# A change to a kernel

A Trainium2 kernel in raw Bass. Each change is traced through the code before it is run; then its result is given, and at the end why.

## The inputs

From the reference program:

~~~python
kernel_name = 'mk_xattn_ffn_d2_seqx_r4_2d5f15'
~~~

The reference program's inputs, by name, type and shape:

~~~text
x: float32 [8, 112, 1024]
ctx_4096: float32 [8, 375, 1024]
mask_BxSxS2_ff0: float32 [8, 112, 375]
L0_xattn_Wq: float32 [1024, 1024]
L0_xattn_bq: float32 [1024]
L0_xattn_Wk: float32 [1024, 1024]
L0_xattn_bk: float32 [1024]
L0_ffn_A: float32 [4, 16, 1024]
L0_ffn_B: float32 [4, 1024, 16]
L0_ffn_Wr: float32 [4, 1024]
L1_xattn_wq: float32 [1024, 4096]
L1_xattn_wk: float32 [1024, 1024]
L1_xattn_wv: float32 [1024, 1024]
L1_xattn_wo: float32 [4096, 1024]
L1_ffn_route_w: float32 [8, 1024]
L1_ffn_A: float32 [8, 16, 1024]
L1_ffn_Bw: float32 [8, 1024, 16]
~~~

## The kernel

This version passes the check below. Parts that the changes do not touch are left out, as marked.

~~~python
import math
from contextlib import ExitStack
import concourse.bass as bass
from concourse import mybir
F32 = mybir.dt.float32
F32R = mybir.dt.float32r
ALU = mybir.AluOpType
ACT = mybir.ActivationFunctionType
AX = mybir.AxisListType.X
P = 128
# ... lines 11 to 17 stand in the diff
QUAD = HALF // SEQ
GROUPS, PER_GROUP = 8, 4
# ... lines 20 to 30 left out
def f32(ap):
    return ap.bitcast(F32)
# ... lines 33 to 41 left out
class NormBuffers:
    def __init__(self, sb, name, slots):
# ... lines 44 to 47 left out
        self.xn = sb(f"{name}_xn", [SEQ, slots, DIM])
# ... lines 49 to 63 left out
def norm_turn(pe, s, buf, n, k, banks, ident):
# ... lines 65 to 93 left out
        self.inv = sb(f"{name}_inv", [SEQ, 1])
# ... lines 95 to 97 left out
def lora_gates(dve, s, buf, n, mid, tri, top, softmax):
# ... lines 99 to 101 left out
    first = e * RANK
# ... lines 103 to 117 left out
    if softmax:
# ... lines 119 to 126 left out
        dve.reciprocal(buf.inv[:, :], buf.tot[:, :]).then_inc(s.chain, 1)
        dve.wait_ge(s.chain, base + 11)
        dve.tensor_scalar(buf.gate[:, :], buf.exs[:, :], buf.inv[:, 0:1], L0_SCALE,
# ... lines 130 to 143 left out
def lora_turn(pe, s, buf, n, bank, ident, passed):
    pe.wait_ge(s.gated, 2 * n + 2)
    take_waits(pe, passed)
    pe.transpose(bank[0:buf.e * RANK, 0:SEQ], buf.mw[:, :], ident[0:SEQ, 0:SEQ]).then_inc(s.turned, 1)
# ... lines 148 to 152 left out
def split_product(pe, out, stationary, moving, first, last):
    for i, (a, b) in enumerate(PASSES):
        mm = pe.matmul(out, stationary[a], moving[b], start=(first and i == 0),
                       stop=(last and i == 2))
    return mm
# ... lines 158 to 164 stand in the diff
        def sb(name, shape, dt=F32, ctx=outer):
            return ctx.enter_context(nc.sbuf_tensor(name, shape, dt))
        def sem(name, ctx=outer):
            return ctx.enter_context(nc.semaphore(name))
        banks = [outer.enter_context(nc.psum_tensor(f"bank{i}", [P, 512], F32)) for i in range(8)]
        k = Shared()
        k.x, k.ctx_nat, k.ctx_t, k.mask, k.ident_in, k.out = x, ctx_nat, ctx_t, mask, ident_in, out
# ... lines 172 to 175 left out
        k.kt_dram, k.v_dram, k.q_dram, k.x2_dram = kt_dram, v_dram, q_dram, x2_dram
        k.banks, k.passed, k.sem = banks, sem("passed"), sem
        k.ident, k.minus_half = sb("ident", [P, P]), sb("minus_half", [SEQ, 1])
        with ExitStack() as heads, ExitStack() as layer0:
            k.qp = sb("qp_then_xn3", [P, CH, TOK], ctx=layer0)
            k.qb = sb("q_dot_bk", [1, TOK], ctx=layer0)
            share_operands(nc, k, layer0)
            query_phase(nc, k)
            with ExitStack() as context, nc.Block() as block:
                keep, keep_pair, _ = buffers_of(nc, context)
                k.w_rest = keep_pair("w_rest", [P, CH - 2, DIM])
                k.k_rotated = keep("k_rotated_sb", [P, 4, KEYS_EVEN])
# ... lines 188 to 213 left out
        self.v_stored = [sem(f"c_v_stored{i}") for i in range(2)]
        self.x_out = [sem(f"c_x_out{i}") for i in range(2)]
# ... lines 216 to 222 stand in the diff
    k.qp_split = [x[:, slot:slot + CH * SEQ].rearrange("p (c t) -> p c t", c=CH) for x in both]
    k.qb_split = [x[0:1, slot + CH * SEQ:slot + (CH + 1) * SEQ] for x in both]
# ... lines 225 to 231 stand in the diff
    act.activation(k.ctx_ring[0][slot][:, 2 * j:2 * j + 2, :], k.c_raw[:, j % 2], ACT.Copy).then_inc(done, 1)
def split_ctx_low(pool, k, j, slot, done):
    pool.tensor_tensor(k.ctx_ring[1][slot][:, 2 * j:2 * j + 2, :], k.c_raw[:, j % 2],
                       f32(k.ctx_ring[0][slot][:, 2 * j:2 * j + 2, :]), ALU.subtract).then_inc(done, 1)
def buffers_of(nc, ctx, side="left"):
    def sb(name, shape, dt=F32):
        return ctx.enter_context(nc.sbuf_tensor(name, shape, dt, side=side))
    def pair(name, shape):
        return [ctx.enter_context(nc.sbuf_tensor(f"{name}_{p}", shape, F32R, side=side)) for p in ("high", "low")]
    def sem(name):
        return ctx.enter_context(nc.semaphore(name))
    return sb, pair, sem
def query_phase(nc, k):
    with ExitStack() as ctx:
        sb, pair, sem = buffers_of(nc, ctx)
        bank = k.banks
        XS = 4
        x_rows = sb("b_x_rows", [SEQ, XS, DIM])
# ... lines 250 to 252 left out
        qt = pair("q0_t", [P, CH, TOK])
# ... lines 254 to 269 left out
        ones_set, half_set = sem("b_ones_set"), sem("b_half_set")
# ... lines 271 to 274 left out
        block = ctx.enter_context(nc.Block())
        @block.sync
        def _(sp):
# ... lines 278 to 281 left out
            def load_w(tiles, i, n, slot):
                sp.wait_ge(w_low, n + 1)
                sp.dma_start(raw[:, slot], tiles[i].rearrange("p c m -> p (c m)")).then_inc(w_in[slot], 16)
            load_x(0)
            load_x(1)
            sp.dma_start(k.ident[:, :], k.ident_in).then_inc(consts, 16)
# ... lines 288 to 301 left out
            for j in range(CH // 2):
                if j >= 2:
                    sp.wait_ge(c_low, j - 1)
                sp.dma_start(k.c_raw[:, j % 2], k.ctx_t[0, :, 2 * j:2 * j + 2, :]).then_inc(c_in[j % 2], 16)
# ... lines 306 to 309 left out
        def _(act):
            def weight_high(i, slot, used):
                act.wait_ge(w_in[slot], 16 * i + 16)
                act.wait_ge(acc, used)
                act.activation(k.w_first[0][:, slot], raw[:, slot], ACT.Copy).then_inc(w_high, 1)
            def rows_high(n):
                for j in range(2):
                    act.wait_ge(s1.turned, 2 * n + j + 1)
                    act.activation(xn[0][:, 4 * j:4 * j + 4, SEQ * n:SEQ * (n + 1)],
                                   bank[4 + 2 * (n % 2) + j][:, 0:HALF].rearrange("p (c t) -> p c t", c=4),
                                   ACT.Copy).then_inc(s1.evacuated, 1)
            def query_high(unit, i, t, h):
                act.wait_ge(acc, unit + 5)
                take_waits(act, k.passed)
                act.activation(qt[0][:, bass.ds(2 * i + t, 1), h * HALF:(h + 1) * HALF],
                               bank[2 * t + h][:, 0:HALF].unsqueeze(1), ACT.Identity,
                               bias=bq_sb[:, bass.ds(2 * i + t, 1)]).then_inc(q_high, 1)
# ... lines 327 to 377 left out
        def _(pool):
# ... lines 379 to 381 left out
            def weight_low(i, slot):
                pool.wait_ge(w_high, 2 * i + slot + 1)
# ... lines 384 to 407 left out
        def _(dve):
            dve.sem_inc(q_done, 4)
            dve.sem_inc(xn_low, 4)
            dve.memset(ones[:, :], 1.0).then_inc(ones_set, 1)
# ... lines 412 to 470 left out
        def _(pe):
# ... lines 472 to 476 left out
            def half_tile(unit, t, h, moving, early=False):
                pe.wait_ge(q_done, unit + (2 if (t, h) == (0, 1) else 1))
                for c in range(CH):
                    if early and c == CH - 1:
                        pe.wait_ge(q_done, 4 + 2 * CH - 1 + h)
                    mm = split_product(pe, bank[2 * t + h][:, 0:HALF], [p[:, t, c, :] for p in w],
                                       [p[:, c, h * HALF:(h + 1) * HALF] for p in moving],
                                       c == 0, c == CH - 1)
                mm.then_inc(acc, 1)
# ... lines 486 to 506 left out
            pe.wait_ge(ones_set, 1)
# ... lines 508 to 511 left out
def key_phase(nc, k, keys, chunks, block):
    with ExitStack() as ctx:
        sb, pair, _ = buffers_of(nc, ctx)
        sem = k.sem
# ... lines 516 to 532 left out
        def _(sp):
            def load_ctx(b, source, js=range(pairs)):
                for j in js:
                    sp.wait_ge(c_low, pairs * (b - 1) + j + 1)
                    sp.dma_start(k.c_raw[:, j % 2], k.ctx_t[source, :, 2 * j:2 * j + 2, :]).then_inc(
# ... lines 538 to 569 left out
            for g in range(GROUPS):
# ... lines 571 to 573 left out
                if g == 4:
                    sp.wait_ge(c_low, pairs * BATCH + 2)
                    for j in range(2):
                        sp.dma_start(k.c_raw[:, j], k.ctx_t[1, :, 2 * j:2 * j + 2, :]).then_inc(chunks.c_in[j], 16)
        @block.scalar
        def _(act):
# ... lines 580 to 584 left out
            act.activation(k.w_first[0][:, 1], k.raw[:, 1], ACT.Copy).then_inc(w_high, 1)
            for n in range(GROUPS - 2):
                act.wait_ge(w_in[n % 2], 16 * (n // 2) + 16)
                take_waits(act, k.passed)
                act.activation(k.w_rest[0][:, n], k.raw[:, n % 2], ACT.Copy).then_inc(w_high, 1)
# ... lines 590 to 593 left out
            act.activation(k.qp_split[0], k.qp[:, :, 0:SEQ], ACT.Copy).then_inc(q_high, 1)
            for c in range(CH - 1):
# ... lines 596 to 598 left out
                act.activation(weight_tile(k, c)[0], k.raw[:, c % 3], ACT.Copy).then_inc(w_high, 1)
        @block.gpsimd
        def _(pool):
            pool.sem_inc(w_low, 2)
            pool.sem_inc(c_low, 2)
            def ctx_low(b, slot, js=range(pairs)):
                for j in js:
                    pool.wait_ge(c_high, pairs * (b - 1) + j + 1)
                    split_ctx_low(pool, k, j, slot, c_low)
# ... lines 608 to 626 left out
        def _(dve):
# ... lines 628 to 632 left out
            with dve.Fori(0, BATCH // 2) as i:
                for t in range(2):
                    for g in range(GROUPS):
# ... lines 636 to 638 left out
                        rotate(dve, bank[g][:, 0:KEYS_EVEN], rope[:, 0, :], rope[:, 1, :],
# ... lines 640 to 645 left out
        def _(pe):
            pe.sem_inc(acc, 16)
            def batch(b, t):
                for g in range(GROUPS):
# ... lines 650 to 652 left out
                    for c in range(CH):
                        if g == 0 and c % 2 == 0 and not (known(b) and b == 0):
# ... lines 655 to 661 stand in the diff
            with pe.Fori(1, BATCH // 2) as i:
                batch(2 * i, 0)
                batch(2 * i + 1, 1)
def rotate(dve, product, cos, sin, straight, crossed):
    half = P // 2
    dve.tensor_tensor(straight, product, cos, ALU.mult)
    dve.tensor_tensor(crossed[0:half], product[half:P], sin[half:P], ALU.mult)
    return dve.tensor_tensor(crossed[half:P], product[0:half], sin[0:half], ALU.mult)
def layer0_phase(nc, k, keys, chunks, q1, ctx, block):
    buffers = k.layer0_only
    sb = buffers_of(nc, buffers)[0]
    sem = k.sem
    bank = k.banks
    score_bank, turn_bank, v_bank, row_banks, xn_banks = bank[0], bank[1], bank[2:4], bank[4:6], bank[6:8]
    width = L0_EXPERTS * RANK + L0_EXPERTS
    ct, cn, qp = k.ctx_ring, k.raw, k.qp_split
    wv = [weight_tile(k, c) for c in range(CH)]
    xr = sb("c_x_rows", [SEQ, 2, DIM])
# ... lines 680 to 688 stand in the diff
    aw, bw = sb("a0_sb", [P, CH, width]), sb("b0_sb", [L0_EXPERTS * RANK, DIM])
    tri = sb("tri0_sb", [SEQ, L0_EXPERTS, L0_EXPERTS])
    consts, ones_set = sem("c_consts"), sem("c_ones_set")
    c_in = chunks.c_in
    c_high, c_low = sem("c_c_high"), sem("c_c_low")
    cn_in, x_in = sem("c_cn_in"), [sem(f"c_x_in{i}") for i in range(2)]
# ... lines 695 to 699 left out
    v_read = sem("c_v_read")
# ... lines 701 to 714 left out
    def _(sp):
        def load_ctx(b, js):
            for j in js:
                sp.wait_ge(c_low, pairs * b + j + 1)
                sp.dma_start(k.c_raw[:, j % 2], k.ctx_t[b, :, 2 * j:2 * j + 2, :]).then_inc(c_in[j % 2], 16)
        def load_rows(i, t):
# ... lines 721 to 743 stand in the diff
                load_rows(i + t, 1 - t)
            for p in range(3):
# ... lines 746 to 760 left out
    def _(act):
        for s in v_stored:
            act.sem_inc(s, 16)
        act.sem_inc(v_read, 2)
        def ctx_high(b, slot, js):
            for j in js:
                act.wait_ge(c_in[j % 2], 16 * (2 * b + j // 2) + 16)
                split_ctx_high(act, k, j, slot, c_high)
        def next_x_high(js):
            for j in js:
                act.activation(k.xn3[0][0][:, 2 * j:2 * j + 2, :], k.qp[:, 2 * j:2 * j + 2, 0:HALF],
                               ACT.Copy).then_inc(x_high, 1)
        def query_high(b):
            act.activation(qp[0], k.qp[:, :, bass.ds(SEQ * b, SEQ)], ACT.Copy).then_inc(q_high, 1)
            act.activation(qb[0], k.qb[:, bass.ds(SEQ * b, SEQ)], ACT.Copy).then_inc(q_high, 1)
# ... lines 776 to 778 left out
        act.activation(qb[0], k.qb[:, 0:SEQ], ACT.Copy).then_inc(q_high, 2)
        act.wait_ge(keys.w_in[1], 16 * (GROUPS // 2 - 1 + 3))
        act.wait_ge(keys.acc, 16 + GROUPS * BATCH)
        act.activation(wv[CH - 1][0], k.raw[:, (CH - 1) % 3], ACT.Copy).then_inc(w_high, 1)
        def batch(i, t, ahead):
            b = 2 * i + t
# ... lines 785 to 791 stand in the diff
            if ahead:
                query_high(b + 1)
            read_v(0)
            if ahead:
                ctx_high(b + 1, 1 - t, (0, 1))
# ... lines 797 to 803 stand in the diff
                ctx_high(b + 1, 1 - t, (2, 3))
            else:
                next_x_high((2, 3))
            read_v(2)
            for j in range(2):
                act.wait_ge(sn.turned, 4 * b + j + 1)
                act.activation(xnt[:, 4 * j:4 * j + 4, :],
                               xn_banks[j][:, 0:HALF].rearrange("p (c t) -> p c t", c=4),
                               ACT.Copy).then_inc(sn.evacuated, 1)
            read_v(3)
            act.wait_ge(sl.chain, 11 * b + 8)
            act.activation(lora.ex[:, :], lora.lg[:, :], ACT.Exp, bias=lora.nmax[:, :]).then_inc(sl.gate_exp, 1)
            act.wait_ge(sl.turned, b + 1)
            act.activation(lora.mwt[:, :], turn_bank[0:L0_EXPERTS * RANK, 0:SEQ],
                           ACT.Copy).then_inc(sl.staged, 1)
            read_v(4)
            if not ahead:
                act.wait_ge(w_in, 16)
                for t in range(2):
                    act.wait_ge(tile_used, t + 1)
                    act.activation(k.w_first[0][:, t], k.raw[:, t], ACT.Copy).then_inc(q1.w_high, 1)
            read_v(5)
            if not ahead:
                for j in range(pairs):
                    act.activation(k.xn3[0][1][:, 2 * j:2 * j + 2, 0:HALF - SEQ],
                                   k.qp[:, 2 * j:2 * j + 2, HALF:TOK - SEQ], ACT.Copy).then_inc(x_high, 1)
            for j in range(2):
# ... lines 831 to 833 left out
                if ahead:
                    act.activation(k.qp[:, 4 * j:4 * j + 4, bass.ds(SEQ * b, SEQ)], turned,
                                   ACT.Copy).then_inc(sn.evacuated, 1)
                else:
                    act.activation(k.xn3[0][1][:, 4 * j:4 * j + 4, HALF - SEQ:HALF], turned,
                                   ACT.Copy).then_inc(x_high, 1)
        batches(act, batch)
    @block.gpsimd
    def _(pool):
# ... lines 843 to 845 left out
        def ctx_low(b, slot):
            for j in range(pairs):
                pool.wait_ge(c_high, pairs * b + j + 1)
                split_ctx_low(pool, k, j, slot, c_low)
        def query_low(b):
            pool.wait_ge(q_high, 2 * b + 1)
            pool.tensor_tensor(qp[1], k.qp[:, :, bass.ds(SEQ * b, SEQ)], f32(qp[0]),
                               ALU.subtract).then_inc(q_low, 1)
            row_low(b)
        def row_low(b):
            pool.wait_ge(q_high, 2 * b + 2)
            pool.tensor_tensor(qb[1], k.qb[:, bass.ds(SEQ * b, SEQ)], f32(qb[0]),
# ... lines 858 to 879 left out
    def _(dve):
        for s in x_out:
# ... lines 882 to 887 stand in the diff
            dve.tensor_reduce(nmax[:, :], score_bank[0:SEQ, 0:KEYS], AX, ALU.max,
                              negate=True).then_inc(maxed, 1)
            dve.wait_ge(exped, b + 1)
            dve.reciprocal(inv[:, :], total[:, :]).then_inc(inverted, 1)
            dve.wait_ge(inverted, b + 1)
            dve.wait_ge(x_in[t], 16 * i + 16)
            for h in range(2):
                dve.wait_ge(attended, 2 * b + h + 1)
                cols = slice(h * 512, (h + 1) * 512)
                dve.scalar_tensor_tensor(out=xr[:, t, cols], in0=row_banks[h][0:SEQ, :], scalar=inv[:, 0:1],
# ... lines 898 to 902 left out
            if not ahead:
                for j in range(pairs):
                    at = slice(2 * j, 2 * j + 2)
# ... lines 906 to 910 left out
            for h in range(2):
                dve.wait_ge(sl.up, 2 * b + h + 1)
                cols = slice(h * 512, (h + 1) * 512)
# ... lines 914 to 918 left out
            if not ahead:
                for j in range(pairs):
                    at = (slice(None), slice(2 * j, 2 * j + 2), slice(0, HALF - SEQ))
# ... lines 922 to 924 left out
                for j in range(2):
                    at = (slice(None), slice(4 * j, 4 * j + 4), slice(HALF - SEQ, HALF))
# ... lines 927 to 931 left out
    def _(pe):
        def batch(i, t, ahead):
            b = 2 * i + t
            def v_piece(p, beside=None):
                kt, h = divmod(p, 2)
                pe.wait_ge(v_read, 6 * b + p + 1)
# ... lines 938 to 940 left out
                for c in range(CH):
                    if p == 0 and c == CH - 1:
# ... lines 943 to 950 stand in the diff
                mm.then_inc(v_acc, 1)
            pe.wait_ge(keys.read, GROUPS * BATCH + 1)
            pe.wait_ge(q_low, 2 * b + 1)
            for c in range(CH):
# ... lines 955 to 962 stand in the diff
                               stop=(part == 1))
            mm.then_inc(scored, 1)
            v_piece(0)
# ... lines 966 to 981 stand in the diff
            norm_turn(pe, sn, ln, 2 * b, 0, xn_banks, k.ident)
            v_piece(3)
# ... lines 984 to 986 left out
            v_piece(4, lambda: lora_turn(pe, sl, lora, b, turn_bank, k.ident, k.passed))
            lora_up(pe, sl, lora, b, [r[0:SEQ, :] for r in row_banks], bw)
            v_piece(5)
            if not ahead:
                pe.sem_inc(q1.acc, 4)
                pe.wait_ge(x_low, pairs)
                for t, cs in ((0, range(CH)), (1, range(CH // 2))):
                    pe.wait_ge(q1.w_low, t + 3)
                    pe.wait_ge(sl.added, 2 * b + t + 1)
                    mm = query_products(pe, k, row_banks[t], t, 0, cs)
                    if t == 0:
                        mm.then_inc(q1.acc, 1)
            norm_turn(pe, sn, ln, 2 * b + 1, 0, xn_banks, k.ident)
        batches(pe, batch)
def query_products(pe, k, bank, t, h, cs, before=None):
    w = [x[:, :, :].rearrange("p s (c m) -> p s c m", c=CH) for x in k.w_first]
    for c in cs:
        if before:
            before(c)
        mm = split_product(pe, bank[:, 0:HALF], [x[:, t, c, :] for x in w],
                           [x[h][:, c, :] for x in k.xn3], c == 0, c == CH - 1)
    return mm
class LastHeads:
    pass
def query1_phase(nc, k, first, q1, buffers, block):
    sb, _, _ = buffers_of(nc, buffers)
    sem = k.sem
# ... lines 1014 to 1074 left out
    def _(act):
        for s in w_in:
            act.sem_inc(s, 16)
        def weight_high(i, t, used):
            act.wait_ge(w_in[t], 16 * i + 16)
            act.wait_ge(acc, used)
            act.activation(k.w_first[0][:, t], k.raw[:, t], ACT.Copy).then_inc(w_high, 1)
# ... lines 1082 to 1109 left out
    def rotated_half(dve, unit, i, t, h):
        slot = unit % 2 if known(unit) else h
        dve.wait_ge(acc, unit + 5)
        dve.wait_ge(ready, unit + 1)
        rotate(dve, by_batch(bank_of(i, t, h)[:, 0:HALF]), cos, sin,
               by_batch(straight[:, slot]), by_batch(crossed[:, slot])).then_inc(read, 1)
# ... lines 1116 to 1181 left out
class AttentionSteps:
    def __init__(self, nc, ctx, k):
        sb, pair, sem = buffers_of(nc, ctx, "right")
        self.k = k
# ... lines 1186 to 1204 stand in the diff
        self.scored, self.masked = sem("e_scored"), sem("e_masked")
        self.negated, self.exped = sem("e_negated"), sem("e_exped")
# ... lines 1207 to 1209 left out
    def load_qk(self, sp, s, b, g):
        if not (known(s) and s < 2):
            sp.wait_ge(self.qk_low, 2 * s - 2)
        sp.dma_start(self.raw_q[:, b % 2], self.k.q_dram[bass.ds(PER_GROUP * g, PER_GROUP), :,
                                                         b * SEQ:(b + 1) * SEQ].rearrange(
            "h p t -> p h t")).then_inc(self.q_in[b % 2], 16)
        sp.dma_start(self.raw_k[:, b % 2], self.k.kt_dram[b, g]).then_inc(self.k_in[b % 2], 16)
# ... lines 1217 to 1223 stand in the diff
        act.wait_ge(self.q_in[t], 16 * half_of(s, u) + 16)
        if not (known(s) and s < 2):
            act.wait_ge(self.scored, 4 * s - 4)
        act.activation(self.q[0][:, t], self.raw_q[:, t], ACT.Copy).then_inc(self.qk_high, 1)
        act.wait_ge(self.k_in[t], 16 * half_of(s, u) + 16)
        act.activation(self.kt[0][:, t], self.raw_k[:, t], ACT.Copy).then_inc(self.qk_high, 1)
    def v_high_part(self, act, s, u):
# ... lines 1231 to 1234 left out
        act.activation(self.v[0][:, t], self.raw_v[:, t], ACT.Copy).then_inc(self.v_high, 1)
    def qk_low_part(self, pool, s, u):
        t = u % 2
        for n, (raw, (high, low)) in enumerate(((self.raw_q, self.q), (self.raw_k, self.kt))):
            pool.wait_ge(self.qk_high, 2 * s + n + 1)
            pool.tensor_tensor(low[:, t], raw[:, t], f32(high[:, t]), ALU.subtract).then_inc(self.qk_low, 1)
    def v_low_part(self, pool, s, u):
        t = u % 2
        pool.wait_ge(self.v_high, s + 1)
        pool.tensor_tensor(self.v[1][:, t], self.raw_v[:, t], f32(self.v[0][:, t]),
                           ALU.subtract).then_inc(self.v_low, 1)
    def scores(self, pe, s, u, heads):
        t = u % 2
        pe.wait_ge(self.qk_low, 2 * s + 2)
        for h in heads:
            if not (known(s) and s < 1 and h < 2):
                pe.wait_ge(self.masked, 4 * s + h - 1)
            split_product(pe, self.s_bank[h % 2][0:SEQ, 0:KEYS_EVEN], [x[:, t, h, :] for x in self.q],
                          [x[:, t, :] for x in self.kt], True, True).then_inc(self.scored, 1)
    def mask_scores(self, dve, s, u, heads):
        t = u % 2
        for h in heads:
            dve.wait_ge(self.scored, 4 * s + h + 1)
# ... lines 1258 to 1264 stand in the diff
            dve.tensor_scalar(self.nm[:, t, h:h + 1], self.mx[:, t, h:h + 1], -1.0, None,
                              ALU.mult).then_inc(self.negated, 1)
    def exps(self, act, s, u, heads):
# ... lines 1268 to 1274 stand in the diff
        dve.wait_ge(self.exped, 4 * s + 4)
# ... lines 1276 to 1282 stand in the diff
    def load(self, sp):
        self.load_qk(sp, 0, 0, 0)
# ... lines 1285 to 1293 left out
    def split_low(self, pool):
        self.qk_low_part(pool, 0, 0)
# ... lines 1296 to 1301 stand in the diff
    bank = k.banks
# ... lines 1303 to 1309 stand in the diff
    ot_second = pair("e_o_t_second", [P, H, HALF])
    wo_second = pair("e_wo_second", [P, H, 256])
    k.b1_sb = sb("b1_sb", [L1_EXPERTS * RANK, DIM])
    sb("unused_after_b1", [P, 512])
    raw_wo = sb("e_raw_wo", [P, 2, H, 256])
# ... lines 1315 to 1321 stand in the diff
    s_buf, v = first.s_buf, first.v
    turned, normed, o_acc, v_low = first.turned, first.normed, first.o_acc, first.v_low
    wo_in = [sem(f"e_wo_in{i}") for i in range(2)]
    wo_high, wo_low = sem("e_wo_high"), sem("e_wo_low")
    pt_high, pt_low = sem("e_pt_high"), sem("e_pt_low")
# ... lines 1327 to 1366 left out
    def _(act):
        def split_wo(s, u, g):
# ... lines 1369 to 1372 left out
            act.activation(wo[0][b], raw_wo[:, b % 2], ACT.Copy).then_inc(wo_high, 1)
        def step(s, u, g):
            more = s + 1 < STEPS
            if s + 2 < STEPS:
                first.qk_high_part(act, s + 2, (u + 2) % 8)
            for c in range(KEY_TILES):
# ... lines 1379 to 1385 stand in the diff
                first.exps(act, s + 1, (u + 1) % 8, (0, 1))
                first.exps(act, s + 1, (u + 1) % 8, (2, 3))
                first.v_high_part(act, s + 1, (u + 1) % 8)
            act.wait_ge(o_acc, s + 1)
            act.activation(ot[0][u // 4][:, :, (u % 4) * SEQ:(u % 4 + 1) * SEQ],
                           o_bank[:, 0:HALF].rearrange("p (h t) -> p h t", h=H), ACT.Copy).then_inc(o_high, 1)
# ... lines 1392 to 1416 left out
    def _(dve):
# ... lines 1418 to 1427 left out
        def step(s, u, g):
            more = s + 1 < STEPS
            if more:
# ... lines 1431 to 1437 stand in the diff
            if more:
                first.mask_scores(dve, s + 1, (u + 1) % 8, (2, 3))
# ... lines 1440 to 1446 left out
            at = (slice(None), slice(None), slice((u % 4) * SEQ, (u % 4 + 1) * SEQ))
            dve.tensor_tensor(ot[1][u // 4][at], o_bank[:, 0:HALF].rearrange("p (h t) -> p h t", h=H),
# ... lines 1449 to 1459 left out
    def _(pe):
        def project(s, u, t):
# ... lines 1462 to 1468 left out
            for h in range(H):
                mm = split_product(pe, y_bank[t][:, 0:HALF],
                                   [x[u % 4][:, h, t * P:(t + 1) * P] for x in wo],
                                   [x[quad][:, h, :] for x in ot], h == 0, h == H - 1)
            mm.then_inc(y_acc, 1)
        def step(s, u, g):
            more = s + 1 < STEPS
            t = u % 2
# ... lines 1477 to 1490 stand in the diff
                last_heads.products(pe, s, 0)
# ... lines 1492 to 1504 left out
            for c in range(KEY_TILES):
                pe.wait_ge(pt_low, 3 * s + c + 1)
                mm = split_product(pe, o_bank[:, 0:HALF], [x[:, t, c, :] for x in v],
                                   [x[:, c, :] for x in pt], c == 0, c == KEY_TILES - 1)
            mm.then_inc(o_acc, 1)
# ... lines 1510 to 1517 left out
    def sb(name, shape):
        size = math.prod(shape[1:])
        at = used[0]
        used[0] = at + size
        flat = region[0:shape[0], at:at + size]
        if len(shape) == 3:
            return flat.rearrange("p (a b) -> p a b", a=shape[1])
        if len(shape) == 4:
            return flat.rearrange("p (a b c) -> p a b c", a=shape[1], b=shape[2])
        return flat
    return sb
def final_phase(nc, k, first, sem, block, y_added, y_of_quad):
    bank = k.banks
    y_banks, xn_banks, mid_bank, turn_bank, up_banks = bank[0:2], bank[2:4], bank[4], bank[5], bank[6:8]
    width = L1_EXPERTS * RANK + L1_EXPERTS
    SLOTS = X_SLOTS
    xr, spare = first.rows[0:SEQ], first.s_buf
    sb = carve(first.mask_region)
# ... lines 1536 to 1570 left out
    def _(act):
        for r in rounds:
            if (b := stage(r, 3)) is not None:
                act.wait_ge(sl.turned, b + 1)
                act.activation(lora.mwt[:, :], turn_bank[0:L1_EXPERTS * RANK, 0:SEQ],
                               ACT.Copy).then_inc(sl.staged, 1)
            if (b := stage(r, 1)) is not None:
                for j in range(2):
                    act.wait_ge(s4.turned, 2 * b + j + 1)
                    act.activation(xnt[:, b % 2, 4 * j:4 * j + 4, :],
                                   xn_banks[j][:, 0:HALF].rearrange("p (c t) -> p c t", c=4),
                                   ACT.Copy).then_inc(s4.evacuated, 1)
            if (b := stage(r, 3)) is not None and b < BATCH - 1:
                for h in range(2):
# ... lines 1585 to 1587 left out
                    act.activation(update(b, h), up_banks[h][0:SEQ, :], ACT.Copy).then_inc(update_read, 1)
# ... lines 1589 to 1601 left out
    def round_of_vectors(dve, r):
# ... lines 1603 to 1616 left out
        if (b := stage(r, 3)) == BATCH - 1:
            x = xr[:, b % SLOTS]
            dve.wait_ge(sl.added, 2 * b)
            for h in range(2):
                dve.wait_ge(sl.up, 2 * b + h + 1)
                cols = slice(h * 512, (h + 1) * 512)
                dve.tensor_tensor(x[:, cols], up_banks[h][0:SEQ, :], x[:, cols],
                                  ALU.add).then_inc(sl.added, 1)
    def round_of_products(pe, r):
        if (b := stage(r, 0)) is not None:
            pe.wait_ge(y_added, y_of_quad[b // QUAD])
            for h in range(2):
                if b:
                    pe.wait_ge(x_summed, 2 * b - 1 + h)
                for c in range(4):
                    mm = pe.transpose(y_banks[h][0:SEQ, c * P:(c + 1) * P],
                                      k.yt[:, 4 * h + c, b * SEQ:(b + 1) * SEQ], k.ident[:, :])
                mm.then_inc(y_turned, 1)
        if (b := stage(r, 3)) is not None:
            lora_turn(pe, sl, lora, b, turn_bank, k.ident, k.passed)
        if (b := stage(r, 1)) is not None:
            if b:
                pe.wait_ge(s4.evacuated, 2 * b)
            norm_turn(pe, s4, ln, b, b % 2, xn_banks, k.ident)
# ... lines 1641 to 1654 left out
def rope_tables(positions, scale):
    import numpy as np
    half = P // 2
    inv_freq = (1.0 / np.float32(10000.0) ** (np.arange(0, P, 2, dtype=np.float32) / np.float32(P))).astype(np.float32)
    angle = (np.arange(positions, dtype=np.float32)[None, :] * inv_freq[:, None]).astype(np.float32)
    table = np.zeros((P, 2, positions), np.float64)
    table[:half, 0] = table[half:, 0] = np.cos(angle.astype(np.float64))
    table[:half, 1] = np.sin(angle.astype(np.float64))
    table[half:, 1] = -table[:half, 1]
    return (table * scale).astype(np.float32)
def kernel(x, ctx_4096, mask_BxSxS2_ff0, L0_xattn_Wq, L0_xattn_bq, L0_xattn_Wk, L0_xattn_bk, L0_ffn_A, L0_ffn_B,
           L0_ffn_Wr, L1_xattn_wq, L1_xattn_wk, L1_xattn_wv, L1_xattn_wo, L1_ffn_route_w, L1_ffn_A, L1_ffn_Bw):
    import numpy as np
    import concourse.bacc as bacc
    from concourse.bass_utils import run_bass_kernel_spmd
# ... lines 1670 to 1676 stand in the diff
        return rows(w.reshape(CH, P, w.shape[1] // P, P).transpose(2, 1, 0, 3))
    def down(a, router):
        a, router = np.asarray(a), np.asarray(router)
        both = np.concatenate([a.reshape(-1, DIM), router], axis=0)
        return rows(both.T.reshape(CH, P, -1).transpose(1, 0, 2))
    def up(b):
        return rows(np.asarray(b).transpose(0, 2, 1).reshape(-1, DIM))
    def triangle(experts):
        t = np.tril(np.ones((experts, experts), np.float32), -1)
# ... lines 1686 to 1692 stand in the diff
        wq1=tiles(L1_xattn_wq), wk1=tiles(L1_xattn_wk),
        wv1=rows(np.asarray(L1_xattn_wv).reshape(CH, P, DIM).transpose(1, 0, 2)), wo1=rows(wo),
        a1=down(L1_ffn_A, L1_ffn_route_w), b1=up(L1_ffn_Bw),
        rope_q=rope_tables(SEQ, float(P) ** -0.5), rope_k=rope_tables(KEYS_EVEN, 1.0),
        ident_in=np.eye(P, dtype=np.float32), tri0_in=triangle(L0_EXPERTS), tri1_in=triangle(L1_EXPERTS))
    nc = bacc.Bacc("TRN2", target_bir_lowering=False, num_devices=1)
    args = {n: nc.dram_tensor(f"in_{n}", a.shape, mybir.dt.from_np(a.dtype), kind="ExternalInput").ap()
            for n, a in arrays.items()}
    out = nc.dram_tensor("out_0", (BATCH, SEQ, DIM), F32, kind="ExternalOutput").ap()
# ... lines 1702 to 1704 left out
~~~

## The check

Each version is built for the chip and then run in the instruction-level simulator with its race detector on. The run must end, and the outputs must be finite and agree with the reference within bounds. A version can fail by a data race, a semaphore race, a deadlock, NaN or inf, wrong values, a read of memory that it has not written, or a refusal by the build. The simulator fills memory that was never written with NaN and refuses most reads of bytes that still belong to an earlier tile.

## Change 1, to the kernel above

~~~diff
--- before.py
+++ after.py
@@ -11,7 +11,8 @@
 BATCH, SEQ, DIM = 8, 112, 1024
 KEYS = 375
 KEYS_EVEN = 376
-KEY_TILES, KEY_TILE = 3, 125
+KEY_TILES = 3
+KEYS_PAD = KEY_TILES * P
 CH = DIM // P
 TOK = BATCH * SEQ
 HALF = TOK // 2
@@ -158,7 +159,7 @@
 def build(nc, x, ctx_nat, ctx_t, mask, wq0_t, wk0, bq, bk, a0, b0, wq1, wk1, wv1, wo1, a1, b1,
           rope_q, rope_k, ident_in, tri0_in, tri1_in, out):
     kt_dram = nc.dram_tensor("k_rotated", (BATCH, GROUPS, P, KEYS_EVEN), F32, kind="Internal").ap()
-    v_dram = nc.dram_tensor("v_rows", (BATCH, KEY_TILES, KEY_TILE, DIM), F32, kind="Internal").ap()
+    v_dram = nc.dram_tensor("v_rows", (KEY_TILES, BATCH, P, DIM), F32, kind="Internal").ap()
     q_dram = nc.dram_tensor("q_rotated", (HEADS, P, TOK), F32, kind="Internal").ap()
     x2_dram = nc.dram_tensor("x_after_layer0", (BATCH, SEQ, DIM), F32, kind="Internal").ap()
     with ExitStack() as outer:
@@ -216,7 +217,7 @@
 def share_operands(nc, k, ctx):
     sb, pair, sem = buffers_of(nc, ctx)
     both = pair("shared_operand", [P, CH * TOK])
-    slot, half = CH * KEYS_EVEN, CH * HALF
+    slot, half = CH * KEYS_PAD, CH * HALF
     k.xn1 = [x[:, :].rearrange("p (c t) -> p c t", c=CH) for x in both]
     k.ctx_ring = [[x[:, at:at + slot].rearrange("p (c k) -> p c k", c=CH) for at in (0, 2 * half - slot)]
                   for x in both]
@@ -225,7 +226,7 @@
     k.xn3 = [[x[:, h * half:(h + 1) * half].rearrange("p (c t) -> p c t", c=CH) for h in range(2)] for x in both]
     k.raw = sb("raw_weights_then_ctx_rows", [P, KEY_TILES, DIM])
     k.w_first = pair("w_first", [P, 2, DIM])
-    k.c_raw = sb("ctx_raw", [P, 2, 2, KEYS_EVEN])
+    k.c_raw = sb("ctx_raw", [P, 2, 2, KEYS_PAD])
 def weight_tile(k, n):
     return [x[:, n] for x in k.w_first] if n < 2 else [x[:, n - 2] for x in k.w_rest]
 def split_ctx_high(act, k, j, slot, done):
@@ -655,7 +656,7 @@
                             pe.wait_ge(c_low, pairs * (b - 1) + c // 2 + 3)
                         mm = split_product(pe, bank[g][:, 0:KEYS_EVEN],
                                            [p[:, c * P:(c + 1) * P] for p in weight_tile(k, g)],
-                                           [p[t][:, c, :] for p in k.ctx_ring], c == 0, c == CH - 1)
+                                           [p[t][:, c, 0:KEYS_EVEN] for p in k.ctx_ring], c == 0, c == CH - 1)
                     mm.then_inc(acc, 1)
             batch(0, 0)
             batch(1, 1)
@@ -680,9 +681,9 @@
     qb = k.qb_split
     ones = sb("ones_row", [1, KEYS_EVEN], F32R)
     nmax, total, inv = sb("c_nmax", [SEQ, 1]), sb("c_total", [SEQ, 1]), sb("c_inv", [SEQ, 1])
-    e = sb("c_exp", [SEQ, KEYS_EVEN])
-    et = sb("c_exp_t", [KEY_TILE, KEY_TILES, SEQ])
-    v_out = sb("v_out", [KEY_TILE, 2, 512])
+    e = sb("c_exp", [SEQ, KEYS_PAD])
+    et = sb("c_exp_t", [P, KEY_TILES, SEQ])
+    v_out = sb("v_out", [P, 2, 512])
     ln = NormBuffers(sb, "ln23", 1)
     xnt = sb("xn2_t", [P, CH, SEQ])
     lora = LoraBuffers(sb, "lora0", L0_EXPERTS)
@@ -721,23 +722,20 @@
             sp.wait_ge(x_out[t], 16 * i + 16)
             sp.dma_start(xr[:, t], k.x[2 * i + t]).then_inc(x_in[t], 16)
         def load_cn(b):
-            sp.dma_start(cn[0:KEY_TILE, :, :],
-                         k.ctx_nat[b].rearrange("(t p) d -> p t d", p=KEY_TILE)).then_inc(cn_in, 16)
+            sp.dma_start(cn[:, :, :], k.ctx_nat[:, b]).then_inc(cn_in, 16)
         for dst, src in ((aw, k.a0), (tri, k.tri0)):
             sp.dma_start(dst[:, :, :], src).then_inc(consts, 16)
         sp.dma_start(bw[:, :], k.b0).then_inc(consts, 16)
         load_rows(0, 0)
         for kt, (split, count) in ((2, (keys.w_low, GROUPS + 7)), (0, (keys.w_low, GROUPS + 8)), (1, (w_low, 1))):
             sp.wait_ge(split, count)
-            for rows in (slice(0, SEQ), slice(SEQ, KEY_TILE)):
-                sp.dma_start(cn[rows, kt, :], k.ctx_nat[0, kt * KEY_TILE + rows.start:
-                                                        kt * KEY_TILE + rows.stop]).then_inc(cn_in, 16)
+            sp.dma_start(cn[:, kt, :], k.ctx_nat[:, 0, kt]).then_inc(cn_in, 16)
         def batch(i, t, ahead):
             b = 2 * i + t
             def store_v(p):
                 sp.wait_ge(v_read, 6 * b + p + 3)
                 kt, h = divmod(p, 2)
-                sp.dma_start(k.v_dram[b, kt, :, h * 512:(h + 1) * 512],
+                sp.dma_start(k.v_dram[kt, b, :, h * 512:(h + 1) * 512],
                              v_out[:, p % 2]).then_inc(v_stored[p % 2], 16)
             if ahead:
                 load_ctx(b + 1, (2, 3))
@@ -785,7 +783,7 @@
             def read_v(p):
                 act.wait_ge(v_acc, 6 * b + p + 1)
                 act.wait_ge(v_stored[p % 2], 16 * (3 * b + p // 2) + 16)
-                act.activation(v_out[:, p % 2], v_bank[p % 2][0:KEY_TILE, :], ACT.Copy).then_inc(v_read, 1)
+                act.activation(v_out[:, p % 2], v_bank[p % 2][:, :], ACT.Copy).then_inc(v_read, 1)
             act.wait_ge(maxed, b + 1)
             act.activation(e[:, 0:KEYS], score_bank[0:SEQ, 0:KEYS], ACT.Exp, bias=nmax[:, :],
                            accum_out=total[:, :]).then_inc(exped, 1)
@@ -797,7 +795,7 @@
             else:
                 next_x_high((0, 1))
             act.wait_ge(e_turned, b + 1)
-            act.activation(et[:, :, :], turn_bank[0:KEY_TILE, 0:KEY_TILES * SEQ].rearrange(
+            act.activation(et[:, :, :], turn_bank[:, 0:KEY_TILES * SEQ].rearrange(
                 "p (c t) -> p c t", c=KEY_TILES), ACT.Copy).then_inc(e_staged, 1)
             read_v(1)
             if ahead:
@@ -882,6 +880,7 @@
             dve.sem_inc(s, 16)
         dve.wait_ge(keys.ready, GROUPS * BATCH + 2)
         dve.memset(f32(ones[:, :]), 1.0).then_inc(ones_set, 1)
+        dve.memset(e[:, KEYS:KEYS_PAD], 0.0).then_inc(ones_set, 1)
         def batch(i, t, ahead):
             b = 2 * i + t
             dve.wait_ge(scored, b + 1)
@@ -943,8 +942,8 @@
                         pe.wait_ge(w_low, 1)
                     if beside and c == CH - 2:
                         beside()
-                    mm = split_product(pe, v_bank[p % 2][0:KEY_TILE, :],
-                                       [q[t][:, c, kt * KEY_TILE:(kt + 1) * KEY_TILE] for q in ct],
+                    mm = split_product(pe, v_bank[p % 2][:, :],
+                                       [q[t][:, c, kt * P:(kt + 1) * P] for q in ct],
                                        [q[:, h * 512:(h + 1) * 512] for q in wv[c]], c == 0, c == CH - 1)
                     if not ahead and p == 5 and c < 2:
                         mm.then_inc(tile_used, 1)
@@ -955,8 +954,8 @@
                 if c % 2 == 0:
                     pe.wait_ge(c_low, pairs * b + c // 2 + 3)
                 split_product(pe, score_bank[0:SEQ, 0:KEYS_EVEN], [q[:, c, :] for q in qp],
-                              [q[t][:, c, :] for q in ct], c == 0, False)
-            pe.wait_ge(ones_set, 1)
+                              [q[t][:, c, 0:KEYS_EVEN] for q in ct], c == 0, False)
+            pe.wait_ge(ones_set, 2)
             pe.wait_ge(q_low, 2 * b + 2)
             for part in range(2):
                 mm = pe.matmul(score_bank[0:SEQ, 0:KEYS_EVEN], qb[part], ones[:, :], start=False,
@@ -966,16 +965,16 @@
             pe.wait_ge(exped, b + 1)
             pe.wait_ge(keys.read, GROUPS * BATCH + GROUPS)
             for kt in range(KEY_TILES):
-                mm = pe.transpose(turn_bank[0:KEY_TILE, kt * SEQ:(kt + 1) * SEQ],
-                                  e[:, kt * KEY_TILE:(kt + 1) * KEY_TILE], k.ident[0:SEQ, 0:SEQ])
+                mm = pe.transpose(turn_bank[:, kt * SEQ:(kt + 1) * SEQ],
+                                  e[:, kt * P:(kt + 1) * P], k.ident[0:SEQ, 0:SEQ])
             mm.then_inc(e_turned, 1)
             v_piece(1)
             pe.wait_ge(e_staged, b + 1)
-            pe.wait_ge(cn_in, 16 * b + 96)
+            pe.wait_ge(cn_in, 16 * b + 48)
             for h in range(2):
                 for kt in range(KEY_TILES):
                     mm = pe.matmul(row_banks[h][0:SEQ, :], et[:, kt, :],
-                                   cn[0:KEY_TILE, kt, h * 512:(h + 1) * 512],
+                                   cn[:, kt, h * 512:(h + 1) * 512],
                                    start=(kt == 0), stop=(kt == KEY_TILES - 1))
                 mm.then_inc(attended, 1)
             v_piece(2)
@@ -1186,19 +1185,19 @@
         self.s_bank = k.banks[0:2]
         H = PER_GROUP
         self.raw_q, self.raw_k = sb("e_raw_q", [P, 2, H, SEQ]), sb("e_raw_k", [P, 2, KEYS_EVEN])
-        self.raw_v = sb("e_raw_v", [KEY_TILE, 2, KEY_TILES, P])
+        self.raw_v = sb("e_raw_v", [P, 2, KEY_TILES, P])
         self.q, self.kt = pair("e_q", [P, 2, H, SEQ]), pair("e_k", [P, 2, KEYS_EVEN])
-        self.v = pair("e_v", [KEY_TILE, 2, KEY_TILES, P])
+        self.v = pair("e_v", [P, 2, KEY_TILES, P])
         self.mask_region = sb("e_mask_then_layer1_ffn", [P, BATCH * KEYS])
         self.mask = self.mask_region[0:SEQ, :].rearrange("q (b s) -> q b s", b=BATCH)
-        self.s_buf = sb("e_scores", [SEQ, 2, H, KEYS])
+        self.s_buf = sb("e_scores", [SEQ, 2, H, KEYS_PAD])
         self.mx, self.nm = sb("e_max", [SEQ, 2, H]), sb("e_nmax", [SEQ, 2, H])
         self.total, self.inv = sb("e_total", [SEQ, 2, H]), sb("e_inv", [SEQ, 2, H])
         self.rows = sb("q_rotated_then_x_rows", [P, X_SLOTS, DIM])
         self.q_rotated = self.rows[:, 0:2, :].rearrange("p s d -> p (s d)")[:, 0:4 * HALF].rearrange(
             "p (n t) -> p n t", n=4)
         self.q_stored = [sem(f"e_q_stored{i}") for i in range(4)]
-        self.mask_in = sem("e_mask_in")
+        self.mask_in, self.padded = sem("e_mask_in"), sem("e_padded")
         self.q_in, self.k_in, self.v_in = ([sem(f"e_{n}_in{i}") for i in range(2)] for n in ("q", "k", "v"))
         self.qk_high, self.qk_low = sem("e_qk_high"), sem("e_qk_low")
         self.v_high, self.v_low = sem("e_v_high"), sem("e_v_low")
@@ -1217,7 +1216,7 @@
     def load_v(self, sp, s, b, g):
         if not (known(s) and s < 2):
             sp.wait_ge(self.v_low, s - 1)
-        sp.dma_start(self.raw_v[:, b % 2], self.k.v_dram[b, :, :, bass.ds(P * g, P)].rearrange(
+        sp.dma_start(self.raw_v[:, b % 2], self.k.v_dram[:, b, :, bass.ds(P * g, P)].rearrange(
             "c p d -> p c d")).then_inc(self.v_in[b % 2], 16)
     def qk_high_part(self, act, s, u):
         t = u % 2
@@ -1258,7 +1257,7 @@
             if not (known(s) and s < 2):
                 dve.wait_ge(self.turned, 3 * s - 3)
             take_waits(dve, self.k.passed)
-            dve.tensor_tensor_reduce(self.s_buf[:, t, h, :], self.s_bank[h % 2][0:SEQ, 0:KEYS], self.mask[:, u, :],
+            dve.tensor_tensor_reduce(self.s_buf[:, t, h, 0:KEYS], self.s_bank[h % 2][0:SEQ, 0:KEYS], self.mask[:, u, :],
                                      1.0, LOWEST, ALU.add, ALU.max,
                                      self.mx[:, t, h:h + 1]).then_inc(self.masked, 1)
             dve.wait_ge(self.masked, 4 * s + h + 1)
@@ -1268,7 +1267,7 @@
         t = u % 2
         for h in heads:
             act.wait_ge(self.negated, 4 * s + h + 1)
-            act.activation(self.s_buf[:, t, h, :], self.s_buf[:, t, h, :], ACT.Exp, bias=self.nm[:, t, h:h + 1],
+            act.activation(self.s_buf[:, t, h, 0:KEYS], self.s_buf[:, t, h, 0:KEYS], ACT.Exp, bias=self.nm[:, t, h:h + 1],
                            accum_out=self.total[:, t, h:h + 1]).then_inc(self.exped, 1)
     def normalise(self, dve, s, u):
         t = u % 2
@@ -1276,7 +1275,7 @@
         dve.reciprocal(self.inv[:, t, :], self.total[:, t, :]).then_inc(self.inverted, 1)
         dve.wait_ge(self.inverted, s + 1)
         for h in range(PER_GROUP):
-            dve.tensor_scalar(self.s_buf[:, t, h, :], self.s_buf[:, t, h, :], self.inv[:, t, h:h + 1], None,
+            dve.tensor_scalar(self.s_buf[:, t, h, 0:KEYS], self.s_buf[:, t, h, 0:KEYS], self.inv[:, t, h:h + 1], None,
                               ALU.mult).then_inc(self.normed, 1)
     def load_mask(self, sp):
         sp.dma_start(self.mask[:, :, :], self.k.mask.rearrange("b q s -> q b s")).then_inc(self.mask_in, 16)
@@ -1296,6 +1295,7 @@
         self.v_low_part(pool, 0, 0)
         self.qk_low_part(pool, 1, 1)
     def take_mask(self, dve):
+        dve.memset(self.s_buf[:, :, :, KEYS:KEYS_PAD], 0.0).then_inc(self.padded, 1)
         dve.wait_ge(self.mask_in, 16)
 def attention_phase(nc, k, first, last_heads, ctx, block):
     sb, pair, sem = buffers_of(nc, ctx)
@@ -1303,7 +1303,7 @@
     p_bank, o_bank, y_bank = bank[2:5], bank[5], bank[6:8]
     H = PER_GROUP
     STEPS = GROUPS * BATCH
-    pt = pair("e_p_t", [KEY_TILE, KEY_TILES, HALF])
+    pt = pair("e_p_t", [P, KEY_TILES, HALF])
     ot_first = pair("e_o_t_first", [P, H, HALF])
     k.xn4_t = sb("xn4_t", [P, 2, CH, SEQ])
     k.yt = sb("y_t", [P, CH, TOK])
@@ -1315,7 +1315,7 @@
     wo_first_high = sb("e_wo_first_high", [P, H, 256], F32R)
     wo_third, wo_fourth = pair("e_wo_third", [P, H, 256]), pair("e_wo_fourth", [P, H, 256])
     k.a1_sb = sb("a1_sb", [P, CH, L1_EXPERTS * RANK + L1_EXPERTS])
-    sb("rotation_of_queries", [P, 416 + 4 * HALF + 2 * SEQ])
+    sb("rotation_of_queries", [P, 448 + 4 * HALF + 2 * SEQ])
     wo_first_low = sb("e_wo_first_low", [P, H, 256], F32R)
     wo = [[x[:, :, :] for x in tiles] for tiles in zip((wo_first_high, wo_first_low), wo_second, wo_third, wo_fourth)]
     ot = [[x[:, :, :] for x in halves] for halves in zip(ot_first, ot_second)]
@@ -1379,7 +1379,7 @@
                 act.wait_ge(turned, 3 * s + c + 1)
                 if s >= 1:
                     act.wait_ge(o_acc, s)
-                act.activation(pt[0][:, c, :], p_bank[c][0:KEY_TILE, 0:HALF], ACT.Copy).then_inc(pt_high, 1)
+                act.activation(pt[0][:, c, :], p_bank[c][:, 0:HALF], ACT.Copy).then_inc(pt_high, 1)
             if g == 0 and wo_tile(u, g) is not None:
                 split_wo(s, u, g)
             if more:
@@ -1431,7 +1431,7 @@
                 first.mask_scores(dve, s + 1, (u + 1) % 8, (0, 1))
             for c in range(KEY_TILES):
                 dve.wait_ge(pt_high, 3 * s + c + 1)
-                dve.tensor_tensor(pt[1][:, c, :], p_bank[c][0:KEY_TILE, 0:HALF], f32(pt[0][:, c, :]),
+                dve.tensor_tensor(pt[1][:, c, :], p_bank[c][:, 0:HALF], f32(pt[0][:, c, :]),
                                   ALU.subtract).then_inc(pt_low, 1)
             if s >= FILLED:
                 add_y(s, u, 0)
@@ -1477,14 +1477,16 @@
             if more:
                 first.scores(pe, s + 1, (u + 1) % 8, (0, 1))
             pe.wait_ge(normed, 4 * s + 4)
+            if s == 0:
+                pe.wait_ge(first.padded, 1)
             for c in range(KEY_TILES):
                 if s >= 1:
                     pe.wait_ge(pt_low, 3 * s - 3 + c + 1)
                 elif c == 2:
                     pe.wait_ge(last_heads.read, last_heads.units + 1)
                 for h in range(H):
-                    mm = pe.transpose(p_bank[c][0:KEY_TILE, h * SEQ:(h + 1) * SEQ],
-                                      s_buf[:, t, h, c * KEY_TILE:(c + 1) * KEY_TILE],
+                    mm = pe.transpose(p_bank[c][:, h * SEQ:(h + 1) * SEQ],
+                                      s_buf[:, t, h, c * P:(c + 1) * P],
                                       k.ident[0:SEQ, 0:SEQ])
                 mm.then_inc(turned, 1)
             if s < FILLED:
@@ -1670,7 +1672,9 @@
     def rows(a):
         return np.ascontiguousarray(a)
     ctx = np.asarray(ctx_4096)
-    ctx_t = np.zeros((BATCH, P, CH, KEYS_EVEN), ctx.dtype)
+    ctx_nat = np.zeros((BATCH, KEYS_PAD, DIM), ctx.dtype)
+    ctx_nat[:, :KEYS] = ctx
+    ctx_t = np.zeros((BATCH, P, CH, KEYS_PAD), ctx.dtype)
     ctx_t[..., :KEYS] = ctx.transpose(0, 2, 1).reshape(BATCH, CH, P, KEYS).transpose(0, 2, 1, 3)
     def tiles(w):
         w = np.asarray(w)
@@ -1686,7 +1690,7 @@
         return rows(np.broadcast_to(t, (SEQ, experts, experts)))
     wo = np.asarray(L1_xattn_wo).reshape(GROUPS, PER_GROUP, P, DIM).transpose(0, 2, 1, 3)
     arrays = dict(
-        x=rows(x), ctx_nat=rows(ctx), ctx_t=ctx_t, mask=rows(mask_BxSxS2_ff0),
+        x=rows(x), ctx_nat=rows(ctx_nat.reshape(BATCH, KEY_TILES, P, DIM).transpose(2, 0, 1, 3)), ctx_t=ctx_t, mask=rows(mask_BxSxS2_ff0),
         wq0_t=tiles(np.asarray(L0_xattn_Wq).T), wk0=tiles(L0_xattn_Wk),
         bq=rows(np.asarray(L0_xattn_bq).reshape(CH, P).T), bk=rows(np.asarray(L0_xattn_bk).reshape(CH, P).T),
         a0=down(L0_ffn_A, L0_ffn_Wr), b0=up(L0_ffn_B),
~~~

### Trace

**Step 1. The diff in order.**
- Constants: `KEY_TILE` 125 goes; `KEYS_PAD` = 3·128 = 384.
- `v_dram` becomes (3, 8, 128, 1024).
- `share_operands`: ring slot 8·384 = 3072 words; `c_raw` [P,2,2,384].
- Key products: moving operand cut to 0:376.
- Layer 0 buffers: `e` 384 wide; `et` and `v_out` on 128 partitions.
- `load_cn` and the three first loads: one DMA each, all partitions, new `ctx_nat` layout; `store_v` indexes `[kt, b]`.
- `read_v`, the `et` copy, `v_piece`, the `e` transposes and the attended matmul go to 128 rows; `cn_in` base 96 becomes 48.
- DVE gains a memset of `e[:, 375:384]`; `ones_set` wait 1 becomes 2.
- `AttentionSteps`: `raw_v`, `v` on P, `s_buf` 384 wide, new `padded`; `load_v` reindexed; mask, exp and normalise cut to 0:375; `take_mask` gains a memset.
- Attention: `pt` on P, placeholder 416 becomes 448, copies and transposes at 128 rows, a wait on `padded`.
- Host: padded `ctx_nat` and `ctx_t`.

**Step 2. Do the views inside `shared_operand` collide?** `half` = 8·448 = 3584, total 7168 words. Ring slot 0 is 0..3072 and slot 1 starts at 7168−3072 = 4096. `qp_split` is 3072..3968; `qb_split` is 3968..4080. The gap to slot 1 is 16 words, so all four are disjoint.

Overlaps in time: `xn1` chunks are 896 wide. Split j writes 768j..768j+768: j=0 lies in chunk 0, j=1 in chunks 0–1, j=2 in 1–2, j=3 (2304..3072) in 2–3. At the old width, j=3 was 2256..3008, also chunks 2–3, and the others match too. A wait counted per chunk would therefore still cover the same data. In batch 7 (t=1), `next_x_high` writes `xn3[0][0]` = 0..3584, which crosses `qp_split` from 3072. ACT passes `act.wait_ge(maxed, b + 1)` earlier, and that comes after `scored`, so the score reads of `qp` are finished. `xn3[0][1]` (3584..7168) is written after `read_v(5)`, whose `v_acc` wait covers ring slot 1.

**Step 3. The context loads.** `ctx_t[b, :, 2j:2j+2, :]` is [128,2,384], as is `c_raw[:, j % 2]`. The ring target `[:, 2j:2j+2, :]` is also [128,2,384]. Every key product and score product reads 0:376, matching `bank[g][:, 0:KEYS_EVEN]`. V products read kt·128..kt·128+128, ending at 384. Columns 375..383 hold host zeros, so nothing unwritten is read.

**Step 4. `cn` and its count.** The host array is (128, 8, 3, 1024). `k.ctx_nat[:, 0, kt]` is [128,1024] and `k.ctx_nat[:, b]` is [128,3,1024], equal to their targets. At b=0 three DMAs give 48, and the wait is 16·0+48. At b=1 the wait is 64 = 48+16; at b=7 it is 160 = 48+7·16. Each wait needs every increment issued so far, which is the Trainium skill's condition on DMA completion (the full count); an early engine increment cannot stand in unless the next `load_cn` is already in flight. The line issuing `load_cn` is left out and unchanged.

Are raw partitions 125..127 free? The split waits (`GROUPS + 7`, `GROUPS + 8`, `w_low` 1) cover whole-slot reads of `raw[:, c % 3]`: weight 5 in slot 2, 6 in slot 0, 7 in slot 1. All partitions are covered.

**Step 5. A register index behind a slice.** `b` = 2i+t may be a register in `k.ctx_nat[:, b]` and `k.v_dram[kt, b, ...]`. `k.ctx_t[b, ...]` in `load_ctx` already carries such a `b`, in first position. No refusal is visible.

**Step 6. V through DRAM.** `v_bank[p % 2][:, :]` receives M=128, N=512, one full bank. `v_out[:, p % 2]` [128,512] goes to `v_dram[kt, b, :, cols]` [128,512]. The reader takes `v_dram[:, b, :, ds]` [3,128,128], rearranged to [128,3,128], equal to `raw_v[:, b % 2]`. Writer and reader both use tile first, batch second. Rows 119..127 of tile 2 are products of zeros.

**Step 7. Does the early memset of `e` hit a live key buffer?** Formerly the first write of `e` came after `maxed`; now DVE writes it at the start. Ahead of both memsets stands `dve.wait_ge(keys.ready, GROUPS * BATCH + 2)`. The rotation scratch has two slots, so an initial credit of 2 makes 66 mean all 64 additions done; the line giving that credit is left out. On that reading no rotation scratch is live. `k_rotated` comes from `keep` and is not freed, so its DMA stores are elsewhere.

Is the pad visible to PE? Both memsets increment `ones_set`, from one engine, and `pe.wait_ge(ones_set, 2)` requires both. The `e` transposes follow it in PE order. ACT writes only `e[:, 0:KEYS]`, so the zeros survive all eight batches.

**Step 8. Layer 0 transposes.** `e[:, kt*P:(kt+1)*P]` is [112,128]; output [128,112] at columns 0, 112, 224, ending at 336 < 512. ACT copies all 128 partitions, all of them written. Contraction K=128 with zero weights times zero rows adds nothing; the softmax `total` accumulates over 375 only.

**Step 9. `s_buf` pads.** The memset covers [112,2,4,9], both t slots. `mask_scores`, `exps` and `normalise` touch 0:375. PE at s=0 waits for `normed` 4 and `padded` 1, then reads three 128-column pieces. At s=1 t=1, the same memset serves; at s=63 nothing has overwritten it. Could the memset strike an earlier tile? The call site of `take_mask` is left out. It stands before DVE's first score write, but whether it follows every earlier user of those bytes cannot be shown. The signature `take_mask(self, dve)` and its `mask_in` wait suggest a place on DVE ahead of its first `mask_scores`.

**Step 10. Address mirroring on the left stack.** Words with the new sizes: `qp` 7168 + `qb` 896 = 8064; `shared_operand` ends at 22400, `raw` 25472, `w_first` 29568, `c_raw` 31104. Attention side: `pt` 2688 + `ot_first` 3584 + `xn4_t` 1792 = 8064; `yt` 15232; `ot_second` 18816; `wo_second` 20864; `b1_sb` 21888; unused 22400; `raw_wo` 24448; `wo_first_high` 25472; third and fourth 29568. Formerly `a1_sb` + 416 had to make `c_raw`'s 1504, giving `a1_sb` = 1088. Now 1088+448 = 1536, exactly `c_raw`. The placeholder tracks the growth, so `wo_first_low` keeps its relation.

**Step 11. Space.** Growth: 32 words in `c_raw`, 32 in the placeholder, 8 in `e`, 72 in `s_buf`; partition widening costs nothing per partition. `X_SLOTS`, expert counts and several tiles are left out, so no total can be formed. `rows` shifts on the right side by 72 words, and its early neighbours are unseen.

**Step 12. Attention products.** `p_bank[c][:, h*SEQ:...]` gets [128,112] four times, 448 columns, one bank. `pt[0][:, c, :]` and its low part copy [128,448]; `v` is [128,128] per tile. Shapes agree. Bank 4 keeps its `last_heads.read` wait, and banks are unchanged. `final_phase` takes `s_buf` as `spare`; its slicing is left out, though the tile only grew.

**Step 13. Weighing.** No printed line yields a fault. Remaining risks are unseen: SBUF room, address reuse around the enlarged `s_buf`, and any leftover use of `KEY_TILE`. The riskiest new access is PE's read of the padded columns of `s_buf`; it is closed by `pe.wait_ge(first.padded, 1)`, and its twin in `e` by `pe.wait_ge(ones_set, 2)`. The forecast is a pass.

Verdict before the run: it passes the check (chance of passing: 82 in 100).

### Result

The version passed the check. It also gave the right result on a Trainium2 chip.

## Why change 1 passed

A near version failed with a data race:

~~~text
RaceCondition: Single-core race (core 0)
WRITE(q_crossed) without proper synchronization with prior op WRITE(e_wo_first_low) which is Pool instruction #199, but this WRITE is only synchronized with Pool instructions through #196.
Prior Instruction I-8218 :  PL TensorTensor wait:S[e_wo_high]>=1 out=[dt.float32r@e_wo_first_low_set:[[1024, 128], [1, 1024]]] in=[dt.float32@e_raw_wo_set:[[2048, 128], [1, 1024]], dt.float32@e_wo_first_high_set:[[1024, 128], [1, 1024]]] op=AluOpType.subtract  update:S[e_wo_low]++1
[cut]
~~~

From that version to this one:

~~~diff
--- before.py
+++ after.py
@@ -1316,5 +1316,5 @@
     wo_third, wo_fourth = pair("e_wo_third", [P, H, 256]), pair("e_wo_fourth", [P, H, 256])
     k.a1_sb = sb("a1_sb", [P, CH, L1_EXPERTS * RANK + L1_EXPERTS])
-    sb("rotation_of_queries", [P, 416 + 4 * HALF + 2 * SEQ])
+    sb("rotation_of_queries", [P, 448 + 4 * HALF + 2 * SEQ])
     wo_first_low = sb("e_wo_first_low", [P, H, 256], F32R)
     wo = [[x[:, :, :] for x in tiles] for tiles in zip((wo_first_high, wo_first_low), wo_second, wo_third, wo_fourth)]
~~~

The easiest place to break is the address mirror on the left stack. `c_raw` grows from 1504 to 1536 words per partition, so what `query1_phase` allocates above it likely moves up by 32. In the attention layout, `wo_first_high` and the pairs `wo_third` and `wo_fourth` end at word 29568, exactly where `c_raw` begins. `a1_sb` and the placeholder `rotation_of_queries` must then keep `wo_first_low` above the rotation buffers.

If `a1_sb` is 1088 words (its expert count is not printed), 1088 + 448 = 1536 matches `c_raw`. The remaining `4 * HALF + 2 * SEQ` is 2016 words, so `wo_first_low` starts at 33120, where the rotation area ends.

The near version kept 416. `wo_first_low` then started at 33088, 32 words inside that area. Its message names exactly this pair: Pool's subtract writing `e_wo_first_low` and a later write of `q_crossed`, synchronized with Pool only through #196 while the prior write is #199. That write is likely the DVE's in `rotate`. In the kernel before the change, 416 against 1504 kept the same distance.

The deciding rule comes from the code and the message: no semaphore orders these two writes, so only disjoint addresses keep them apart. The version with 448 passed the check and was right on the chip; the near version on a chip is not run.

The trace in hindsight. The forecast was right. Step 10 decided it: it summed both layouts to 29568 and found that `1088+448 = 1536, exactly c_raw`, so `wo_first_low` keeps its relation. It did not name `q_crossed` as the buffer at stake, and 1088 was inferred from the passing layout, not read from printed shapes. Step 13 named the `s_buf` pad as the riskiest access instead. Steps 4, 7, 9, 11 and 12 rested partly on left-out lines: the later `load_cn`, the credit on `keys.ready`, the call site of `take_mask`, the space total and the slicing of `spare`. The pass settles for this version the doubts about room, reuse around `s_buf` and a leftover `KEY_TILE`.

To carry over. When a padded buffer grows in a stack-allocated layout whose later phase reproduces the earlier addresses with a placeholder, re-add both layouts in words and check that the placeholder grew by the same amount, because buffers kept apart only by address have no semaphore between them.
